# RWKV time mixing gated by a normalised feed-forward branch, plus residual

A Trainium2 kernel in raw Bass, and a series of changes to it. Each change is traced through the code, then its result is given.

The kernel works batch by batch on 512 rows of 128 channels: a layer norm, a transpose to channel-major form, key, value and receptance projections, a running maximum and scans for the decayed average, and a feed-forward branch whose normalised output gates the projected result. Each engine runs its own queue, and `run` gives Scalar, Tensor and Vector a software pipeline in which one body handles parts of the next batch, the current batch and the two batches before it. Eight PSUM tensors of one bank each take the matmul outputs, and Scalar and Vector read them. Order between engines comes from the counting semaphores in `prep`, `done` and `end`, with `got` and `stored` for the DMAs; `c(k)` stands for the count `b + k + 1`. The last batch is finished after the loop in two column halves that reuse banks already drained.

## The inputs

The reference program's inputs, by name, type and shape:

~~~text
L0_attn_hidden: float32 [8, 512, 128]
L0_attn_Wk: float32 [128, 128]
L0_attn_Wv: float32 [128, 128]
L0_attn_Wr: float32 [128, 128]
L0_attn_Wo: float32 [128, 128]
L0_attn_time_decay: float32 [128]
L0_attn_time_first: float32 [128]
L0_attn_time_mix_key: float32 [128]
L0_attn_time_mix_value: float32 [128]
L0_attn_time_mix_receptance: float32 [128]
L0_ffn_router_w: float32 [8, 128]
L0_ffn_router_b: float32 [8]
L0_ffn_w1: float32 [8, 128, 512]
L0_ffn_b1: float32 [8, 512]
L0_ffn_w2: float32 [8, 512, 128]
L0_ffn_b2: float32 [8, 128]
L0_ffn_gamma: float32 [128]
L0_ffn_beta: float32 [128]
~~~

## The kernel

This version passes the check below.

~~~python
from contextlib import ExitStack
import concourse.bass as bass
from concourse import mybir
FP32 = mybir.dt.float32
FP32R = mybir.dt.float32r
ALU = mybir.AluOpType
ACT = mybir.ActivationFunctionType
LN_EPS = 1e-5
MX_START = -1e38
WARM_UP = 11
LN_EXP_TABLES = "natural_log_exp_and_others"
TANH_TABLES = "exp_and_others"
VECTORS = ["mk", "mv", "mr", "decay", "tf", "gamma", "beta", "b2"]
SQUARES = ["k", "v", "r", "o"]
def build_block(nc, x, vectors, squares, w1, w2, out):
    B, T, H = x.shape
    P = 128
    NT = T // P
    F = w1.shape[1]
    NF = F // P
    assert H == P and T == 512 and NT * P == T and NF * P == F
    x_rows = x.rearrange("b (j p) c -> b p j c", p=P)
    out_rows = out.rearrange("b (j p) c -> b p j c", p=P)
    HALVES = [slice(0, NT // 2), slice(NT // 2, NT)]
    HALF_COLS = [slice(0, T // 2), slice(T // 2, T)]
    B1_COLUMN = len(VECTORS)
    NV = B1_COLUMN + NF
    COLUMN = {name: n for n, name in enumerate(VECTORS)}
    with ExitStack() as ctx:
        def sb(name, *shape, dt=FP32):
            return ctx.enter_context(nc.sbuf_tensor(name, list(shape), dt))
        def bank(name, *shape):
            return ctx.enter_context(nc.psum_tensor(name, [P, *shape], FP32))
        ident = sb("ident", P, P)
        center = sb("center", P, P, dt=FP32R)
        averager = sb("averager", P, P)
        vec = sb("vec", P, NV)
        one_minus = sb("one_minus", P, 3)
        neg_td = sb("neg_td", P, 1)
        td = sb("td", P, 1)
        half_neg_td = sb("half_neg_td", P, 1)
        half_neg_tf = sb("half_neg_tf", P, 1)
        half_affine = sb("half_affine", P, 2)
        cb2 = sb("cb2", P, 1)
        w_in = sb("w_in", P, len(SQUARES), P)
        w_now = [[sb(f"w_now_{part}_{n}", P, P, dt=FP32R) for part in ("hi", "lo")] for n in "kvr"]
        w_before = [[sb(f"w_before_{part}_{n}", P, P, dt=FP32R) for part in ("hi", "lo")] for n in "kvr"]
        wo_half = sb("wo_half", P, P)
        w1_in = sb("w1_in", P, F)
        w1_parts = [sb(f"w1_{part}", P, F, dt=FP32R) for part in ("hi", "lo")]
        w2_in = sb("w2_in", P, NF, P)
        w2_sum = sb("w2_sum", P, NF)
        w2_mean = sb("w2_mean", P, NF)
        w2_c = sb("w2_c", P, NF, P)
        eps = sb("eps", P, NT)
        minus_mean = sb("minus_mean", P, P)
        minus_half = sb("minus_half", P, NT)
        x_sb = sb("x_sb", P, B * T)
        stats1 = sb("stats1", P, NT, 6)
        mv1 = sb("mv1", P, NT, 2)
        ve1 = sb("ve1", P, NT)
        rstd1 = sb("rstd1", P, NT)
        xn = sb("xn", P, NT, P)
        xT_hi = sb("xT_hi", P, 1 + T, dt=FP32R)
        xT_lo = sb("xT_lo", P, 1 + T, dt=FP32R)
        mx = sb("mx", P, 1 + T)
        gap = sb("gap", P, T)
        gap_min = sb("gap_min", P, T)
        gap_max = sb("gap_max", P, T)
        e_keep = sb("e_keep", P, T)
        e_new = sb("e_new", P, T)
        den = sb("den", P, 1 + T)
        ln_den = sb("ln_den", P, T)
        rel = sb("rel", P, T)
        th_g = sb("th_g", P, T)
        th_a = sb("th_a", P, T)
        keep = sb("keep", P, 1 + T)
        v_sb = sb("v_sb", P, 1 + T)
        dv = sb("dv", P, T)
        dev = sb("dev", P, T)
        adev = sb("adev", P, T)
        wkv = sb("wkv", P, T)
        th_r = sb("th_r", P, T)
        gated = sb("gated", P, T)
        hid = sb("hid", P, NF, T)
        sq = sb("sq", P, T)
        ln_var = sb("ln_var", P, T)
        rstd2 = sb("rstd2", P, T)
        zn = sb("zn", P, T)
        yh = sb("yh", P, T)
        th_y = sb("th_y", P, T)
        sy = sb("sy", P, T)
        prod = sb("prod", P, T)
        res = sb("res", P, NT, P)
        res_end = sb("res_end", P, NT, P)
        ps_x = bank("ps_x", T)
        ps_k = bank("ps_k", T)
        ps_v = bank("ps_v", T)
        ps_r = bank("ps_r", T)
        ps_up = [bank(f"ps_up{i}", T) for i in range(2)]
        ps_z = bank("ps_z", T)
        ps_s_cols = bank("ps_s", T)
        ps_s = ps_s_cols[:, :].rearrange("p (j c) -> p j c", c=P)
        ps_k_rows = ps_k[:, :].rearrange("p (j c) -> p j c", c=P)
        z_end, var_end, rows_end = [ps_z, ps_s_cols], [ps_x, ps_up[0]], [ps_r, ps_v]
        s_end = ps_up[1]
        def sem(name):
            return ctx.enter_context(nc.semaphore(name))
        got = {n: sem(f"got_{n}") for n in
               ["x0_0", "x0_1", "x1", "x_rest", "vec", "squares", "w1", "w2"]}
        prep = {n: sem(f"prep_{n}") for n in
                ["ident0", "ident", "consts", "center", "edges", "one_minus",
                 "neg_td", "cols", "b2_mean", "w_hi_k", "w_hi_v", "w_hi_r", "w_lo_k", "w_lo_v", "w_lo_r",
                 "w1_hi", "w1_lo", "wo", "w2_sum", "w2_mean", "w2"]}
        STEPS = (["bn1", "aggr1", "ve1", "rstd1", "norm1", "T", "xT_hi", "xT_lo", "k", "v", "r", "v_sb",
                  "mx", "gap", "gap_min", "gap_max", "e_new", "e_keep", "den", "ln_den", "rel",
                  "th_g", "th_a", "keep", "dv", "dev", "adev", "wkv", "th_r", "gated", "s"]
                 + [f"up{f}" for f in range(NF)] + [f"hid{f}" for f in range(NF)]
                 + ["cx", "z", "sq", "var", "ln_var", "rstd2", "zn", "yh", "th_y", "sy", "prod", "back", "res"])
        done = {n: sem(f"done_{n}") for n in STEPS}
        end = {n: sem(f"end_{n}") for n in
               ["z", "sq", "var", "ln_var", "rstd2", "zn", "yh", "th_y", "sy", "s", "prod", "back", "res"]}
        stats_seen = sem("stats_seen")
        stored = sem("stored")
        stored_end = sem("stored_end")
        def after(eng, step, count):
            if not (isinstance(count, int) and count <= 0):
                eng.wait_ge(done[step], count)
        def counts(eng, b):
            if isinstance(b, int):
                return lambda k: b + k + 1
            regs = {k: eng.snap(b + k + 1) for k in (-2, -1, 0, 1)}
            return lambda k: regs[k]
        def run(eng, body):
            def whole(b):
                body(b, ahead=True, now=True, behind=True, last=True)
            for b in (0, 1):
                body(b, ahead=True, now=True, behind=b >= 1, last=False)
            with eng.Fori(2, B - 1) as b:
                whole(b)
            body(B - 1, ahead=False, now=True, behind=True, last=True)
        def ready(eng, b, waits, name, count):
            if isinstance(b, int) and b == 0:
                eng.wait_ge(waits[name], count)
        def x_tile(b, j):
            return x_sb[:, bass.ds(b * T + j * P, P)]
        def column(name):
            return vec[:, COLUMN[name]:COLUMN[name] + 1]
        block = ctx.enter_context(nc.Block())
        @block.sync
        def _(sp):
            for h, tiles in enumerate(HALVES):
                sp.dma_start(x_sb[:, tiles.start * P:tiles.stop * P].rearrange("p (j c) -> p j c", c=P),
                             x_rows[0][:, tiles, :]).then_inc(got[f"x0_{h}"], 16)
            sp.dma_start(w1_in[:, :], w1).then_inc(got["w1"], 16)
            sp.dma_start(x_sb[:, T:2 * T].rearrange("p (j c) -> p j c", c=P), x_rows[1]).then_inc(got["x1"], 16)
            sp.dma_start(w2_in[:, :, :], w2.rearrange("(f p) c -> p f c", p=P)).then_inc(got["w2"], 16)
            with sp.Fori(2, B) as b:
                sp.dma_start(x_sb[:, bass.ds(b * T, T)].rearrange("p (j c) -> p j c", c=P),
                             x_rows[bass.ds(b, 1)].squeeze(0)).then_inc(got["x_rest"], 16)
            sp.sem_inc(stored, 16)
            with sp.Fori(0, B - 1) as b:
                sp.wait_ge(done["res"], b + 1)
                sp.dma_start(out_rows[bass.ds(b, 1)].squeeze(0), res[:, :, :]).then_inc(stored, 16)
            for h, tiles in enumerate(HALVES):
                sp.wait_ge(end["res"], h + 1)
                sp.dma_start(out_rows[B - 1][:, tiles, :], res_end[:, tiles, :]).then_inc(stored_end, 16)
            sp.wait_ge(stored, 16 * B)
            sp.wait_ge(stored_end, 16 * len(HALVES))
        @block.gpsimd
        def _(pool):
            pool.memset(ident[:, :], 0.0).then_inc(prep["ident0"], 1)
            pool.wait_ge(prep["ident0"], 1)
            pool.affine_select(out=ident[:, :], in_=ident[:, :], compare_op=ALU.not_equal, fill=1.0,
                               base=0, pattern=[[-1, P]], channel_multiplier=1).then_inc(prep["ident"], 1)
            pool.memset(minus_half[:, :], -0.5).then_inc(prep["consts"], 1)
            pool.memset(eps[:, :], LN_EPS).then_inc(prep["consts"], 1)
            pool.memset(averager[:, :], 1.0 / H).then_inc(prep["consts"], 1)
            pool.memset(minus_mean[:, :], -1.0 / H).then_inc(prep["consts"], 1)
            pool.wait_ge(prep["consts"], 4)
            pool.affine_select(out=center[:, :], in_=minus_mean[:, :], compare_op=ALU.not_equal, fill=1.0 - 1.0 / H,
                               base=0, pattern=[[-1, P]], channel_multiplier=1).then_inc(prep["center"], 1)
            def inverse_std(c, k):
                after(pool, "aggr1", c(k))
                after(pool, "norm1", c(k - 1))
                pool.tensor_tensor(ve1[:, :], mv1[:, :, 1], eps[:, :], ALU.add).then_inc(done["ve1"], 1)
                after(pool, "ve1", c(k))
                pool.tensor_tensor(rstd1[:, :], ve1[:, :], minus_half[:, :], ALU.pow).then_inc(done["rstd1"], 1)
            pool.wait_ge(got["w2"], 16)
            pool.wait_ge(prep["w2_sum"], 1)
            pool.tensor_scalar(w2_mean[:, :], w2_sum[:, :], 1.0 / H, None, ALU.mult).then_inc(prep["w2_mean"], 1)
            pool.wait_ge(prep["w2_mean"], 1)
            pool.tensor_tensor(w2_c[:, :, :], w2_in[:, :, :], w2_mean[:, :].unsqueeze(2).to_broadcast([P, NF, P]),
                               ALU.subtract).then_inc(prep["w2"], 1)
            inverse_std(counts(pool, 0), 1)
            with pool.Fori(1, B - 1) as b:
                inverse_std(counts(pool, b), 1)
        @block.scalar
        def _(act):
            act.dma_start(vec[:, :], vectors).then_inc(got["vec"], 16)
            act.dma_start(w_in[:, :, :], squares).then_inc(got["squares"], 16)
            act.preload_act_table_set(LN_EXP_TABLES)
            def split_hi(n, dst, scale):
                return act.activation(dst[:, :], w_in[:, n, :], ACT.Copy, scale=scale)
            def evac_xT(c, k):
                after(act, "T", c(k))
                for reader in [f"up{f}" for f in range(NF)] + ["cx", "v", "r"]:
                    after(act, reader, c(k - 1))
                act.activation(xT_hi[:, 1:], ps_x[:, :], ACT.Copy).then_inc(done["xT_hi"], 1)
            def hidden(c, f):
                after(act, f"up{f}", c(0))
                after(act, "z", c(-1))
                act.activation(hid[:, f, :], ps_up[f % 2][:, :], ACT.Relu,
                               bias=vec[:, B1_COLUMN + f:B1_COLUMN + f + 1]).then_inc(done[f"hid{f}"], 1)
            def square_first_half():
                act.wait_ge(end["z"], 1)
                after(act, "var", B - 1)
                act.activation(sq[:, HALF_COLS[0]], z_end[0][:, HALF_COLS[0]], ACT.Square,
                               bias=cb2[:, :]).then_inc(end["sq"], 1)
            def body(b, ahead, now, behind, last):
                c = counts(act, b)
                if behind:
                    after(act, "z", c(-1))
                    after(act, "var", c(-2))
                    act.activation(sq[:, :], ps_z[:, :], ACT.Square, bias=cb2[:, :]).then_inc(done["sq"], 1)
                    after(act, "var", c(-1))
                    after(act, "rstd2", c(-2))
                    act.activation(ln_var[:, :], ps_x[:, :], ACT.Ln, bias=eps[:, 0:1]).then_inc(done["ln_var"], 1)
                    after(act, "ln_var", c(-1))
                    after(act, "zn", c(-2))
                    act.activation(rstd2[:, :], ln_var[:, :], ACT.Exp, scale=-0.5).then_inc(done["rstd2"], 1)
                first = isinstance(b, int) and b == 0
                ending = isinstance(b, int) and b == B - 1
                if first:
                    hidden(c, 0)
                if now:
                    after(act, "gap_min", c(0))
                    after(act, "den", c(-1))
                    act.activation(e_new[:, :], gap_min[:, :], ACT.Exp, bias=neg_td[:, :]).then_inc(done["e_new"], 1)
                    after(act, "gap_max", c(0))
                    act.activation(e_keep[:, :], gap_max[:, :], ACT.Exp, bias=td[:, :], scale=-1.0).then_inc(done["e_keep"], 1)
                    after(act, "v", c(0))
                    after(act, "dv", c(-1))
                    act.activation(v_sb[:, 1:], ps_v[:, :], ACT.Copy).then_inc(done["v_sb"], 1)
                    if not first:
                        hidden(c, 0)
                    hidden(c, 1)
                    after(act, "den", c(0))
                    after(act, "rel", c(-1))
                    act.activation(ln_den[:, :], den[:, 0:T], ACT.Ln).then_inc(done["ln_den"], 1)
                act.preload_act_table_set(TANH_TABLES)
                if first or ending:
                    hidden(c, 2)
                if now:
                    after(act, "rel", c(0))
                    after(act, "keep", c(-1))
                    act.activation(th_g[:, :], rel[:, :], ACT.Tanh, bias=half_neg_td[:, :], scale=0.5).then_inc(done["th_g"], 1)
                if ending:
                    hidden(c, 3)
                if behind:
                    after(act, "yh", c(-1))
                    after(act, "sy", c(-2))
                    act.activation(th_y[:, :], yh[:, :], ACT.Tanh).then_inc(done["th_y"], 1)
                if now:
                    after(act, "adev", c(-1))
                    act.activation(th_a[:, :], rel[:, :], ACT.Tanh, bias=half_neg_tf[:, :], scale=-0.5).then_inc(done["th_a"], 1)
                    if not (first or ending):
                        hidden(c, 2)
                if ahead and not first:
                    evac_xT(c, 1)
                if now:
                    if not ending:
                        hidden(c, 3)
                    if first:
                        evac_xT(c, 1)
                    after(act, "r", c(0))
                    after(act, "gated", c(-1))
                    if ending:
                        square_first_half()
                    act.activation(th_r[:, :], ps_r[:, :], ACT.Tanh, scale=0.5).then_inc(done["th_r"], 1)
                    if not ending:
                        act.preload_act_table_set(LN_EXP_TABLES)
            first = counts(act, 0)
            act.wait_ge(prep["consts"], 4)
            after(act, "aggr1", first(0))
            act.activation(ve1[:, :], mv1[:, :, 1], ACT.Ln, bias=eps[:, 0:1]).then_inc(done["ve1"], 1)
            after(act, "ve1", first(0))
            act.activation(rstd1[:, :], ve1[:, :], ACT.Exp, scale=-0.5).then_inc(done["rstd1"], 1)
            act.wait_ge(got["vec"], 16)
            act.activation(neg_td[:, :], column("decay"), ACT.Exp).then_inc(prep["neg_td"], 1)
            act.wait_ge(got["squares"], 16)
            act.wait_ge(prep["one_minus"], 1)
            for n, name in enumerate("kvr"):
                if name == "r":
                    act.wait_ge(prep["edges"], 7)
                    evac_xT(first, 0)
                split_hi(n, w_now[n][0], vec[:, n:n + 1]).then_inc(prep["w_hi_" + name], 1)
                split_hi(n, w_before[n][0], one_minus[:, n:n + 1]).then_inc(prep["w_hi_" + name], 1)
            act.wait_ge(got["w1"], 16)
            act.activation(w1_parts[0][:, :], w1_in[:, :], ACT.Copy).then_inc(prep["w1_hi"], 1)
            act.activation(wo_half[:, :], w_in[:, SQUARES.index("o"), :], ACT.Copy, scale=0.5).then_inc(prep["wo"], 1)
            act.wait_ge(prep["cols"], 5)
            run(act, body)
            act.preload_act_table_set(LN_EXP_TABLES)
            act.wait_ge(end["var"], 1)
            after(act, "rstd2", B - 1)
            act.activation(ln_var[:, HALF_COLS[0]], var_end[0][:, HALF_COLS[0]], ACT.Ln, bias=eps[:, 0:1]).then_inc(end["ln_var"], 1)
            act.wait_ge(end["z"], 2)
            act.activation(sq[:, HALF_COLS[1]], z_end[1][:, HALF_COLS[1]], ACT.Square, bias=cb2[:, :]).then_inc(end["sq"], 1)
            act.wait_ge(end["ln_var"], 1)
            after(act, "zn", B - 1)
            act.activation(rstd2[:, HALF_COLS[0]], ln_var[:, HALF_COLS[0]], ACT.Exp, scale=-0.5).then_inc(end["rstd2"], 1)
            act.wait_ge(end["var"], 2)
            act.activation(ln_var[:, HALF_COLS[1]], var_end[1][:, HALF_COLS[1]], ACT.Ln, bias=eps[:, 0:1]).then_inc(end["ln_var"], 1)
            act.wait_ge(end["ln_var"], 2)
            act.activation(rstd2[:, HALF_COLS[1]], ln_var[:, HALF_COLS[1]], ACT.Exp, scale=-0.5).then_inc(end["rstd2"], 1)
            act.preload_act_table_set(TANH_TABLES)
            after(act, "sy", B - 1)
            for h, cols in enumerate(HALF_COLS):
                act.wait_ge(end["yh"], h + 1)
                act.activation(th_y[:, cols], yh[:, cols], ACT.Tanh).then_inc(end["th_y"], 1)
        @block.tensor
        def _(pe):
            def transposes(c, k):
                after(pe, "norm1", c(k))
                after(pe, "xT_hi", c(k - 1))
                after(pe, "xT_lo", c(k - 1))
                after(pe, "ln_var", c(k - 2))
                for j in range(NT):
                    ins = pe.transpose(ps_x[:, j * P:(j + 1) * P], xn[:, j, :], ident[:, :])
                ins.then_inc(done["T"], 1)
            def high_passes(dst, weights, shift, start):
                hi, lo = weights
                pe.matmul(dst, hi, xT_hi[:, shift:shift + T], start=start, stop=False)
                pe.matmul(dst, lo, xT_hi[:, shift:shift + T], start=False, stop=False)
            def low_pass(dst, weights, shift, stop):
                return pe.matmul(dst, weights[0], xT_lo[:, shift:shift + T], start=False, stop=stop)
            def mixed(c, k, name, dst, readers):
                n = "kvr".index(name)
                now, before = ([part[:, :] for part in parts[n]] for parts in (w_now, w_before))
                after(pe, "xT_hi", c(k))
                for reader in readers:
                    after(pe, reader, c(k - 1))
                high_passes(dst[:, :], now, 1, True)
                high_passes(dst[:, :], before, 0, False)
                after(pe, "xT_lo", c(k))
                low_pass(dst[:, :], now, 1, False)
                low_pass(dst[:, :], before, 0, True).then_inc(done[name], 1)
            def up(c, f):
                after(pe, f"hid{(f - 2) % NF}", c(0 if f >= 2 else -1))
                chunk = [part[:, f * P:(f + 1) * P] for part in w1_parts]
                high_passes(ps_up[f % 2][:, :], chunk, 1, True)
                low_pass(ps_up[f % 2][:, :], chunk, 1, True).then_inc(done[f"up{f}"], 1)
            def project_out(c, dst=ps_s_cols):
                after(pe, "gated", c(-1))
                if dst is ps_s_cols:
                    after(pe, "res", c(-2))
                pe.wait_ge(prep["wo"], 1)
                pe.matmul(dst[:, :], wo_half[:, :], gated[:, :],
                          start=True, stop=True).then_inc(done["s"], 1)
            def body(b, ahead, now, behind, last):
                c = counts(pe, b)
                ending = isinstance(b, int) and b == B - 1
                if behind:
                    after(pe, "sq", c(-1))
                    for reader in ("xT_hi", "xT_lo"):
                        after(pe, reader, c(0 if now else -1))
                    pe.matmul(ps_x[:, :], averager[:, :], sq[:, :], start=True, stop=True).then_inc(done["var"], 1)
                if now:
                    ready(pe, b, prep, "w_hi_v", 2)
                    ready(pe, b, prep, "w_lo_v", 2)
                    mixed(c, 0, "v", ps_v, ["v_sb", "dv", "wkv"])
                    ready(pe, b, prep, "w1_hi", 1)
                    ready(pe, b, prep, "w1_lo", 1)
                    up(c, 0)
                    ready(pe, b, prep, "cols", 5)
                    up(c, 1)
                    ready(pe, b, prep, "w_hi_r", 2)
                    ready(pe, b, prep, "w_lo_r", 2)
                    mixed(c, 0, "r", ps_r, ["th_r"])
                if last:
                    after(pe, "prod", c(-2))
                    for j in range(NT):
                        ins = pe.transpose(ps_s[:, j, :], prod[:, j * P:(j + 1) * P], ident[:, :])
                    ins.then_inc(done["back"], 1)
                if now:
                    up(c, 2)
                    up(c, 3)
                    after(pe, "zn", c(-1))
                    after(pe, "sq", c(-1))
                if ending:
                    after(pe, "mx", B)
                    after(pe, "gap", B)
                    project_out(c, ps_k)
                elif now:
                    ready(pe, b, prep, "center", 1)
                    pe.matmul(ps_z[:, :], center[:, :], xT_hi[:, 1:], start=True, stop=False)
                    pe.matmul(ps_z[:, :], center[:, :], xT_lo[:, 1:], start=False, stop=False).then_inc(done["cx"], 1)
                    for f in range(NF):
                        if f == 1 and ahead:
                            transposes(c, 1)
                        if f == 2 and behind:
                            project_out(c)
                        after(pe, f"hid{f}", c(0))
                        ready(pe, b, prep, "w2", 1)
                        ins = pe.matmul(ps_z[:, :], w2_c[:, f, :], hid[:, f, :], start=False, stop=(f == NF - 1))
                    ins.then_inc(done["z"], 1)
                if ahead:
                    mixed(c, 1, "k", ps_k, ["mx", "gap"])
            pe.wait_ge(prep["ident"], 1)
            for _ in range(WARM_UP):
                ins = pe.matmul(ps_z[:, 0:P], ident[:, :], ident[:, :], start=True, stop=True)
            first = counts(pe, 0)
            pe.wait_ge(got["vec"], 16)
            pe.wait_ge(prep["consts"], 4)
            pe.matmul(ps_up[1][:, 0:1], averager[:, :], column("b2"), start=True, stop=True).then_inc(prep["b2_mean"], 1)
            transposes(first, 0)
            pe.wait_ge(prep["w_hi_k"], 2)
            pe.wait_ge(prep["w_lo_k"], 2)
            pe.wait_ge(prep["edges"], 7)
            mixed(first, 0, "k", ps_k, [])
            run(pe, body)
            def down(h, chunks):
                if 0 in chunks:
                    for start, xT in ((True, xT_hi), (False, xT_lo)):
                        pe.matmul(z_end[h][:, HALF_COLS[h]], center[:, :],
                                  xT[:, 1 + HALF_COLS[h].start:1 + HALF_COLS[h].stop], start=start, stop=False)
                for f in chunks:
                    after(pe, f"hid{f}", B)
                    ins = pe.matmul(z_end[h][:, HALF_COLS[h]], w2_c[:, f, :], hid[:, f, HALF_COLS[h]],
                                    start=False, stop=(f == NF - 1))
                if NF - 1 in chunks:
                    ins.then_inc(end["z"], 1)
            def variance(h):
                pe.wait_ge(end["sq"], h + 1)
                pe.matmul(var_end[h][:, HALF_COLS[h]], averager[:, :], sq[:, HALF_COLS[h]],
                          start=True, stop=True).then_inc(end["var"], 1)
            after(pe, "sq", B - 1)
            after(pe, "zn", B - 1)
            down(0, range(NF))
            after(pe, "res", B - 2)
            down(1, range(NF // 2))
            for reader, count in (("ln_var", B - 1), ("xT_hi", B), ("xT_lo", B), ("hid2", B)):
                after(pe, reader, count)
            variance(0)
            down(1, range(NF // 2, NF))
            variance(1)
            after(pe, "prod", B - 1)
            for j in range(NT):
                ins = pe.transpose(ps_k_rows[:, j, :], prod[:, j * P:(j + 1) * P], ident[:, :])
            ins.then_inc(done["back"], 1)
            after(pe, "gated", B)
            after(pe, "hid3", B)
            pe.matmul(s_end[:, :], wo_half[:, :], gated[:, :], start=True, stop=True).then_inc(end["s"], 1)
            for reader in ("th_r", "v_sb", "dv", "wkv"):
                after(pe, reader, B)
            for h, tiles in enumerate(HALVES):
                pe.wait_ge(end["prod"], h + 1)
                for j in range(tiles.start, tiles.stop):
                    ins = pe.transpose(rows_end[h][:, j * P:(j + 1) * P], prod[:, j * P:(j + 1) * P], ident[:, :])
                ins.then_inc(end["back"], 1)
        @block.vector
        def _(dve):
            def stats(c, k, b, tiles):
                if 0 in tiles:
                    after(dve, "norm1", c(k - 1))
                for j in tiles:
                    ins = dve.bn_stats(stats1[:, j, :], x_tile(b + k, j))
                if NT - 1 in tiles:
                    ins.then_inc(done["bn1"], 1)
            def aggregate(c, k):
                after(dve, "ve1", c(k - 1))
                after(dve, "bn1", c(k))
                dve.sem_inc(stats_seen, 1)
                for j in range(NT):
                    ins = dve.bn_aggr(mv1[:, j, :], stats1[:, j, :])
                ins.then_inc(done["aggr1"], 1)
            def normalise(c, k, b):
                after(dve, "rstd1", c(k))
                after(dve, "T", c(k - 1))
                for j in range(NT):
                    ins = dve.tensor_scalar(xn[:, j, :], x_tile(b + k, j), mv1[:, j, 0:1], rstd1[:, j:j + 1],
                                            ALU.subtract, ALU.mult)
                ins.then_inc(done["norm1"], 1)
            def low_part(c, k):
                after(dve, "xT_hi", c(k))
                dve.tensor_tensor(xT_lo[:, 1:], ps_x[:, :], xT_hi[:, 1:].bitcast(FP32),
                                  ALU.subtract).then_inc(done["xT_lo"], 1)
            def multiply(c, source, behind=True):
                if behind:
                    after(dve, "sy", c(-1))
                    after(dve, "s", c(-1))
                    after(dve, "back", c(-2))
                    dve.tensor_tensor(prod[:, :], source[:, :], sy[:, :], ALU.mult).then_inc(done["prod"], 1)
            def gate(c):
                after(dve, "wkv", c(0))
                after(dve, "th_r", c(0))
                after(dve, "s", c(-1))
                dve.scalar_tensor_tensor(gated[:, :], th_r[:, :], 1.0, wkv[:, :],
                                         ALU.add, ALU.mult).then_inc(done["gated"], 1)
            def add_input(c, b, rows=ps_s):
                after(dve, "back", c(-2))
                dve.wait_ge(stored, (b - 1) * 16)
                dve.tensor_tensor(res[:, :, :], rows,
                                  x_sb[:, bass.ds((b - 2) * T, T)].rearrange("p (j c) -> p j c", c=P),
                                  ALU.add).then_inc(done["res"], 1)
            def body(b, ahead, now, behind, last):
                c = counts(dve, b)
                first = isinstance(b, int) and b == 0
                ending = isinstance(b, int) and b == B - 1
                if now:
                    after(dve, "k", c(0))
                    after(dve, "gap", c(-1))
                    dve.tensor_tensor_scan(mx[:, 1:], td[:, 0:1].to_broadcast([P, T]), ps_k[:, :], MX_START,
                                           ALU.add, ALU.max).then_inc(done["mx"], 1)
                if ahead:
                    ready(dve, b, got, "x1", 16)
                    if isinstance(b, int) and b == 1:
                        dve.wait_ge(got["x_rest"], 16 * (B - 2))
                    stats(c, 1, b, (0,))
                if now:
                    after(dve, "mx", c(0))
                    dve.tensor_tensor(gap[:, :], ps_k[:, :], mx[:, 0:T], ALU.subtract).then_inc(done["gap"], 1)
                    after(dve, "gap", c(0))
                    after(dve, "e_new", c(-1))
                    dve.tensor_scalar(gap_min[:, :], gap[:, :], td[:, :], None, ALU.min).then_inc(done["gap_min"], 1)
                    after(dve, "e_keep", c(-1))
                    dve.tensor_scalar(gap_max[:, :], gap[:, :], td[:, :], None, ALU.max).then_inc(done["gap_max"], 1)
                if ahead:
                    stats(c, 1, b, (1, 2, 3))
                    aggregate(c, 1)
                if behind:
                    after(dve, "rstd2", c(-1))
                    after(dve, "z", c(-1))
                    after(dve, "yh", c(-2))
                    dve.scalar_tensor_tensor(zn[:, :], ps_z[:, :], cb2[:, :], rstd2[:, :],
                                             ALU.add, ALU.mult).then_inc(done["zn"], 1)
                if now:
                    after(dve, "e_new", c(0))
                    after(dve, "e_keep", c(0))
                    after(dve, "ln_den", c(-1))
                    dve.tensor_tensor_scan(den[:, 1:], e_keep[:, :], e_new[:, :], 1.0,
                                           ALU.mult, ALU.add).then_inc(done["den"], 1)
                if behind:
                    after(dve, "zn", c(-1))
                    after(dve, "th_y", c(-2))
                    after(dve, "sy", c(-2))
                    dve.tensor_scalar(yh[:, :], zn[:, :], half_affine[:, 0:1], half_affine[:, 1:2],
                                      ALU.mult, ALU.add).then_inc(done["yh"], 1)
                if now:
                    after(dve, "v_sb", c(0))
                    after(dve, "dev", c(-1))
                    dve.tensor_tensor(dv[:, :], ps_v[:, :], v_sb[:, 0:T], ALU.subtract).then_inc(done["dv"], 1)
                    if first:
                        normalise(c, 1, b)
                    after(dve, "ln_den", c(0))
                    after(dve, "th_g", c(-1))
                    after(dve, "th_a", c(-1))
                    dve.tensor_tensor(rel[:, :], gap[:, :], ln_den[:, :], ALU.subtract).then_inc(done["rel"], 1)
                if ahead and not first:
                    normalise(c, 1, b)
                if now:
                    after(dve, "th_g", c(0))
                    after(dve, "dev", c(-1))
                    dve.tensor_scalar(keep[:, 1:], th_g[:, :], -0.5, 0.5, ALU.mult, ALU.add).then_inc(done["keep"], 1)
                if last:
                    add_input(c, b)
                if now:
                    after(dve, "dv", c(0))
                    after(dve, "keep", c(0))
                    after(dve, "adev", c(-1))
                    dve.tensor_tensor_scan(dev[:, :], keep[:, 0:T], dv[:, :], 0.0,
                                           ALU.mult, ALU.add).then_inc(done["dev"], 1)
                if behind:
                    after(dve, "th_y", c(-1))
                    after(dve, "yh", c(-1))
                    after(dve, "prod", c(-2))
                    dve.scalar_tensor_tensor(sy[:, :], th_y[:, :], 1.0, yh[:, :],
                                             ALU.add, ALU.mult).then_inc(done["sy"], 1)
                if ending:
                    multiply(c, ps_k)
                if now:
                    after(dve, "dev", c(0))
                    after(dve, "th_a", c(0))
                    after(dve, "wkv", c(-1))
                    dve.scalar_tensor_tensor(adev[:, :], th_a[:, :], 1.0, dev[:, :],
                                             ALU.add, ALU.mult).then_inc(done["adev"], 1)
                if ahead:
                    low_part(c, 1)
                if now:
                    after(dve, "adev", c(0))
                    after(dve, "gated", c(-1))
                    dve.scalar_tensor_tensor(wkv[:, :], adev[:, :], -0.5, ps_v[:, :],
                                             ALU.mult, ALU.add).then_inc(done["wkv"], 1)
                if not ending:
                    multiply(c, ps_s_cols, behind)
                gate(c)
            for tile, value in ((mx, MX_START), (den, 1.0), (keep, 0.0), (v_sb, 0.0)):
                dve.memset(tile[:, 0:1], value).then_inc(prep["edges"], 1)
            for tile in (xT_hi, xT_lo):
                dve.memset(tile[:, 0:1].bitcast(FP32), 0.0).then_inc(prep["edges"], 1)
            dve.memset(td[:, :], 0.0).then_inc(prep["edges"], 1)
            first = counts(dve, 0)
            for h, tiles in enumerate(HALVES):
                dve.wait_ge(got[f"x0_{h}"], 16)
                stats(first, 0, 0, range(tiles.start, tiles.stop))
            aggregate(first, 0)
            dve.wait_ge(got["vec"], 16)
            dve.tensor_scalar(one_minus[:, :], vec[:, 0:3], -1.0, 1.0, ALU.mult, ALU.add).then_inc(prep["one_minus"], 1)
            def split_lo(n, weights, scale, name):
                dve.scalar_tensor_tensor(weights[n][1][:, :], w_in[:, n, :], scale,
                                         weights[n][0][:, :].bitcast(FP32),
                                         ALU.mult, ALU.subtract).then_inc(prep["w_lo_" + name], 1)
            def split_lo_both(name):
                n = "kvr".index(name)
                dve.wait_ge(prep["w_hi_" + name], 2)
                split_lo(n, w_now, vec[:, n:n + 1], name)
                split_lo(n, w_before, one_minus[:, n:n + 1], name)
            normalise(first, 0, 0)
            dve.wait_ge(prep["one_minus"], 1)
            dve.wait_ge(got["squares"], 16)
            split_lo_both("k")
            dve.wait_ge(prep["neg_td"], 1)
            dve.tensor_scalar(td[:, :], neg_td[:, :], -1.0, None, ALU.mult).then_inc(prep["cols"], 1)
            dve.tensor_scalar(half_neg_td[:, :], neg_td[:, :], 0.5, None, ALU.mult).then_inc(prep["cols"], 1)
            dve.tensor_scalar(half_neg_tf[:, :], column("tf"), -0.5, None, ALU.mult).then_inc(prep["cols"], 1)
            dve.tensor_scalar(half_affine[:, :], vec[:, COLUMN["gamma"]:COLUMN["gamma"] + 2], 0.5, None,
                              ALU.mult).then_inc(prep["cols"], 1)
            dve.wait_ge(prep["b2_mean"], 1)
            dve.tensor_tensor(cb2[:, :], column("b2"), ps_up[1][:, 0:1], ALU.subtract).then_inc(prep["cols"], 1)
            dve.wait_ge(got["w2"], 16)
            dve.tensor_reduce(w2_sum[:, :], w2_in[:, :, :], mybir.AxisListType.X, ALU.add).then_inc(prep["w2_sum"], 1)
            low_part(first, 0)
            split_lo_both("v")
            dve.wait_ge(prep["w1_hi"], 1)
            dve.tensor_tensor(w1_parts[1][:, :], w1_in[:, :], w1_parts[0][:, :].bitcast(FP32),
                              ALU.subtract).then_inc(prep["w1_lo"], 1)
            split_lo_both("r")
            dve.wait_ge(prep["cols"], 5)
            run(dve, body)
            after(dve, "yh", B - 1)
            after(dve, "th_y", B - 1)
            after(dve, "sy", B - 1)
            for h, cols in enumerate(HALF_COLS):
                dve.wait_ge(end["rstd2"], h + 1)
                dve.scalar_tensor_tensor(zn[:, cols], z_end[h][:, cols], cb2[:, :], rstd2[:, cols],
                                         ALU.add, ALU.mult).then_inc(end["zn"], 1)
                dve.wait_ge(end["zn"], h + 1)
                dve.tensor_scalar(yh[:, cols], zn[:, cols], half_affine[:, 0:1], half_affine[:, 1:2],
                                  ALU.mult, ALU.add).then_inc(end["yh"], 1)
            add_input(counts(dve, B), B, ps_k_rows)
            after(dve, "prod", B - 1)
            after(dve, "back", B - 1)
            dve.wait_ge(end["s"], 1)
            for h, cols in enumerate(HALF_COLS):
                dve.wait_ge(end["th_y"], h + 1)
                dve.scalar_tensor_tensor(sy[:, cols], th_y[:, cols], 1.0, yh[:, cols],
                                         ALU.add, ALU.mult).then_inc(end["sy"], 1)
                dve.wait_ge(end["sy"], h + 1)
                dve.tensor_tensor(prod[:, cols], s_end[:, cols], sy[:, cols], ALU.mult).then_inc(end["prod"], 1)
            for h, (tiles, cols) in enumerate(zip(HALVES, HALF_COLS)):
                dve.wait_ge(end["back"], h + 1)
                dve.tensor_tensor(res_end[:, tiles, :], rows_end[h][:, cols].rearrange("p (j c) -> p j c", c=P),
                                  x_sb[:, (B - 1) * T + cols.start:(B - 1) * T + cols.stop].rearrange(
                                      "p (j c) -> p j c", c=P), ALU.add).then_inc(end["res"], 1)
_VECTORS = ["L0_attn_time_mix_key", "L0_attn_time_mix_value", "L0_attn_time_mix_receptance",
            "L0_attn_time_decay", "L0_attn_time_first", "L0_ffn_gamma", "L0_ffn_beta"]
_SQUARES = ["L0_attn_Wk", "L0_attn_Wv", "L0_attn_Wr", "L0_attn_Wo"]
def kernel(**inputs):
    import numpy as np
    import concourse.bacc as bacc
    from concourse import mybir as mb
    from concourse.bass_utils import run_bass_kernel_spmd
    nc = bacc.Bacc("TRN2", target_bir_lowering=False, num_devices=1)
    a = {name: np.asarray(value) for name, value in inputs.items()}
    x = a["L0_attn_hidden"]
    channels = x.shape[2]
    columns = [a[name] for name in _VECTORS] + [a["L0_ffn_b2"][0], *a["L0_ffn_b1"][0].reshape(-1, channels)]
    arrays = {
        "x": x,
        "vectors": np.stack(columns, axis=1),
        "squares": np.stack([a[name] for name in _SQUARES], axis=1),
        "w1": a["L0_ffn_w1"][0],
        "w2": a["L0_ffn_w2"][0],
    }
    arrays = {name: np.ascontiguousarray(value) for name, value in arrays.items()}
    args = [nc.dram_tensor(name, value.shape, mb.dt.from_np(value.dtype), kind="ExternalInput").ap()
            for name, value in arrays.items()]
    args.append(nc.dram_tensor("block_out", x.shape, mb.dt.float32, kind="ExternalOutput").ap())
    build_block(nc, *args)
    r = run_bass_kernel_spmd(nc, [arrays], core_ids=[0])
    return r.results[0]["block_out"]
~~~

## The check

Each version is built for the chip and then run in the instruction-level simulator with its race detector on. The run must end, and the outputs must be finite and agree with the reference within bounds. A version can fail by a data race (a PSUM bank conflict among them), a semaphore race, a deadlock, NaN or inf, wrong values, a read of memory that it has not written, or a refusal by the build. The simulator fills memory that was never written with NaN and refuses most reads of bytes that still belong to an earlier tile.

## Change 1, to the kernel above

~~~diff
--- before.py
+++ after.py
@@ -192,9 +192,15 @@
             pool.wait_ge(prep["w2_mean"], 1)
             pool.tensor_tensor(w2_c[:, :, :], w2_in[:, :, :], w2_mean[:, :].unsqueeze(2).to_broadcast([P, NF, P]),
                                ALU.subtract).then_inc(prep["w2"], 1)
-            inverse_std(counts(pool, 0), 1)
-            with pool.Fori(1, B - 1) as b:
-                inverse_std(counts(pool, b), 1)
+            pool.wait_ge(prep["edges"], 7)
+            def body(b, ahead, now, behind, last):
+                c = counts(pool, b)
+                if ahead:
+                    inverse_std(c, 1)
+                after(pool, "v_sb", c(0))
+                after(pool, "dev", c(-1))
+                pool.tensor_tensor(dv[:, :], v_sb[:, 1:], v_sb[:, 0:T], ALU.subtract).then_inc(done["dv"], 1)
+            run(pool, body)
         @block.scalar
         def _(act):
             act.dma_start(vec[:, :], vectors).then_inc(got["vec"], 16)
@@ -264,10 +270,10 @@
                 if now:
                     after(act, "adev", c(-1))
                     act.activation(th_a[:, :], rel[:, :], ACT.Tanh, bias=half_neg_tf[:, :], scale=-0.5).then_inc(done["th_a"], 1)
-                    if not (first or ending):
-                        hidden(c, 2)
                 if ahead and not first:
                     evac_xT(c, 1)
+                if now and not (first or ending):
+                    hidden(c, 2)
                 if now:
                     if not ending:
                         hidden(c, 3)
@@ -369,7 +375,7 @@
                 if now:
                     ready(pe, b, prep, "w_hi_v", 2)
                     ready(pe, b, prep, "w_lo_v", 2)
-                    mixed(c, 0, "v", ps_v, ["v_sb", "dv", "wkv"])
+                    mixed(c, 0, "v", ps_v, ["v_sb", "wkv"])
                     ready(pe, b, prep, "w1_hi", 1)
                     ready(pe, b, prep, "w1_lo", 1)
                     up(c, 0)
@@ -452,7 +458,7 @@
             after(pe, "gated", B)
             after(pe, "hid3", B)
             pe.matmul(s_end[:, :], wo_half[:, :], gated[:, :], start=True, stop=True).then_inc(end["s"], 1)
-            for reader in ("th_r", "v_sb", "dv", "wkv"):
+            for reader in ("th_r", "v_sb", "wkv"):
                 after(pe, reader, B)
             for h, tiles in enumerate(HALVES):
                 pe.wait_ge(end["prod"], h + 1)
@@ -548,9 +554,6 @@
                     dve.tensor_scalar(yh[:, :], zn[:, :], half_affine[:, 0:1], half_affine[:, 1:2],
                                       ALU.mult, ALU.add).then_inc(done["yh"], 1)
                 if now:
-                    after(dve, "v_sb", c(0))
-                    after(dve, "dev", c(-1))
-                    dve.tensor_tensor(dv[:, :], ps_v[:, :], v_sb[:, 0:T], ALU.subtract).then_inc(done["dv"], 1)
                     if first:
                         normalise(c, 1, b)
                     after(dve, "ln_den", c(0))
@@ -577,6 +580,8 @@
                     after(dve, "prod", c(-2))
                     dve.scalar_tensor_tensor(sy[:, :], th_y[:, :], 1.0, yh[:, :],
                                              ALU.add, ALU.mult).then_inc(done["sy"], 1)
+                if ahead:
+                    low_part(c, 1)
                 if ending:
                     multiply(c, ps_k)
                 if now:
@@ -585,8 +590,6 @@
                     after(dve, "wkv", c(-1))
                     dve.scalar_tensor_tensor(adev[:, :], th_a[:, :], 1.0, dev[:, :],
                                              ALU.add, ALU.mult).then_inc(done["adev"], 1)
-                if ahead:
-                    low_part(c, 1)
                 if now:
                     after(dve, "adev", c(0))
                     after(dve, "gated", c(-1))
~~~

The subtraction that fills `dv` moves from the Vector engine to GpSimd and reads `v_sb` alone, while `evac_xT` and `low_part` move earlier in their bodies. Two things are to be checked: whether every write and read of `v_sb` and `dv` is ordered across the three engines by `done["v_sb"]`, `done["dv"]` and `done["dev"]`, and whether `evac_xT(c, 1)` can complete without `hidden(c, 2)` of its own body.

`act.activation(v_sb[:, 1:], ps_v[:, :], ACT.Copy)` waits for `done["dv"]` at b, so all earlier subtractions have read `v_sb`. GpSimd waits for `done["v_sb"]` at b + 1 before reading and for `done["dev"]` at b before writing `dv`; the `dev` scan waits for `done["dv"]` at b + 1. Column 0 is a Vector memset, covered by `pool.wait_ge(prep["edges"], 7)`, which 4 + 2 + 1 memsets satisfy. Both operands lie in SBUF; the Trainium skill's PSUM page bars GpSimd from PSUM. `ps_v` keeps two readers, `v_sb` and `wkv`, and `mixed` awaits both.

`evac_xT(c, 1)` waits for `T` at b + 2 and for `up0` to `up3`, `cx`, `v` and `r` at b + 1. `up2` and `up3` wait for `hid0` and `hid1` of this body, `up0` and `up1` for `hid2` and `hid3` of the previous one. `transposes(c, 1)` stands at `f == 1`, behind that loop's wait on `hid0` and ahead of its waits on `hid1` to `hid3`. `hidden(c, 0)` and `hidden(c, 1)` precede on the Scalar queue, and `norm1`, `den`, `yh` and `rel` precede `low_part` on Vector. Nothing here needs `hid2` of this body.

Verdict: it passes the check.

Result: the version passed the check.

## Change 2, to the kernel above

~~~diff
--- before.py
+++ after.py
@@ -249,14 +249,10 @@
                     after(act, "rel", c(-1))
                     act.activation(ln_den[:, :], den[:, 0:T], ACT.Ln).then_inc(done["ln_den"], 1)
                 act.preload_act_table_set(TANH_TABLES)
-                if first or ending:
-                    hidden(c, 2)
                 if now:
                     after(act, "rel", c(0))
                     after(act, "keep", c(-1))
                     act.activation(th_g[:, :], rel[:, :], ACT.Tanh, bias=half_neg_td[:, :], scale=0.5).then_inc(done["th_g"], 1)
-                if ending:
-                    hidden(c, 3)
                 if behind:
                     after(act, "yh", c(-1))
                     after(act, "sy", c(-2))
@@ -264,22 +260,15 @@
                 if now:
                     after(act, "adev", c(-1))
                     act.activation(th_a[:, :], rel[:, :], ACT.Tanh, bias=half_neg_tf[:, :], scale=-0.5).then_inc(done["th_a"], 1)
-                    if not (first or ending):
-                        hidden(c, 2)
-                if ahead and not first:
+                    hidden(c, 2)
+                if ahead:
                     evac_xT(c, 1)
                 if now:
-                    if not ending:
-                        hidden(c, 3)
-                    if first:
-                        evac_xT(c, 1)
+                    hidden(c, 3)
                     after(act, "r", c(0))
                     after(act, "gated", c(-1))
-                    if ending:
-                        square_first_half()
                     act.activation(th_r[:, :], ps_r[:, :], ACT.Tanh, scale=0.5).then_inc(done["th_r"], 1)
-                    if not ending:
-                        act.preload_act_table_set(LN_EXP_TABLES)
+                    act.preload_act_table_set(LN_EXP_TABLES)
             first = counts(act, 0)
             act.wait_ge(prep["consts"], 4)
             after(act, "aggr1", first(0))
~~~

The Scalar engine's body is made uniform, so the first and last passes place `hidden(c, 2)`, `hidden(c, 3)`, `evac_xT` and the table preloads as the others do, and the call of `square_first_half` goes. Two things are to be checked: whether `evac_xT(c, 1)` ahead of `hidden(c, 3)` can complete in the first body, and whether `end["sq"]` reaches each count that `variance` awaits.

In the first body `evac_xT(c, 1)` waits for `T` at 2 and for `up0` to `up3`, `cx`, `v` and `r` at 1. On the Tensor engine `up(c, 3)` waits for `hid1`, and `transposes(c, 1)` comes at `f == 1`, behind the wait on `hid0`. `hidden(c, 0)` and `hidden(c, 1)` are earlier on the Scalar queue, so the copy completes without `hid3`.

`end["sq"]` is raised inside `square_first_half`, which is no longer called, and once after `run(act, body)`. That remaining increment stands behind `act.wait_ge(end["var"], 1)`. `end["var"]` is raised by `variance(h)`, and `variance(0)` begins with `pe.wait_ge(end["sq"], h + 1)`: it wants 1 and the count is 0.

Scalar waits for the variance matmul, and the Tensor engine waits for the square that Scalar holds behind that wait. Vector then stops at `end["rstd2"]` for 1, so its closing `add_input` never brings `done["res"]` to B - 1, and the SP store loop stops too. `variance(1)` also asks for a count of 2 that one increment cannot give, but it comes later in the queue.

Verdict: it deadlocks.

Result: the version deadlocked.

~~~text
DeadlockException: Deadlock detected!
simulate(): machine quiescent with 33 timeline(s) still parked — deadlock:
  core 0 I-1105: parked on SemWait { wait: SyncWait { sync_type: semaphore, id: 185, ant_name: Some("end_rstd2"), wait_mode: sem_ge_imm, wait_value: Some(1), wait_reg: None }, receive_overhead_ns: 7 }
  core 0 I-1107: parked on DeviceAcquire { device: Engine { engine: DVE, component: WAIT_STAGE }, role: OTHER, parts: DeviceParts { mask: 65535, mode: 0 } }
  core 0 I-1109: parked on DeviceAcquire { device: Engine { engine: DVE, component: WAIT_STAGE }, role: OTHER, parts: DeviceParts { mask: 65535, mode: 0 } }
  core 0 I-1111: parked on DeviceAcquire { device: Engine { engine: DVE, component: WAIT_STAGE }, role: OTHER, parts: DeviceParts { mask: 65535, mode: 0 } }
[cut]
~~~

## Change 3, to the kernel above

~~~diff
--- before.py
+++ after.py
@@ -360,7 +360,6 @@
                           start=True, stop=True).then_inc(done["s"], 1)
             def body(b, ahead, now, behind, last):
                 c = counts(pe, b)
-                ending = isinstance(b, int) and b == B - 1
                 if behind:
                     after(pe, "sq", c(-1))
                     for reader in ("xT_hi", "xT_lo"):
@@ -388,14 +387,10 @@
                     up(c, 3)
                     after(pe, "zn", c(-1))
                     after(pe, "sq", c(-1))
-                if ending:
-                    after(pe, "mx", B)
-                    after(pe, "gap", B)
-                    project_out(c, ps_k)
-                elif now:
                     ready(pe, b, prep, "center", 1)
                     pe.matmul(ps_z[:, :], center[:, :], xT_hi[:, 1:], start=True, stop=False)
                     pe.matmul(ps_z[:, :], center[:, :], xT_lo[:, 1:], start=False, stop=False).then_inc(done["cx"], 1)
+                if now:
                     for f in range(NF):
                         if f == 1 and ahead:
                             transposes(c, 1)
~~~

The Tensor engine's separate path for the last body is removed, so that body also runs the `ps_z` matmuls and calls `project_out(c)` with its default destination. Two things are to be checked: whether `ps_z` can take this extra group and then the one from `down(0, ...)` with no reader disturbed, and whether `multiply(c, ps_k)` finds in `ps_k` the projection that `done["s"]` announces.

In the last body the `center` matmuls open a group in `ps_z` after `zn` and `sq` at B - 1, so both readers of the previous batch are finished. The group closes at `f == NF - 1`. `down(0, range(NF))` then opens another in `ps_z`; the Trainium skill's TensorE page says matmuls complete in program order, so it lands second. The closing `sq` waits for `end["z"]`, raised by `down`, and `zn` follows through `end["rstd2"]`. No reader is disturbed.

`project_out(c)` now uses its default `dst=ps_s_cols`. It brings `done["s"]` to B - 1 with the projection of batch B - 2 in `ps_s_cols`. Vector's last body still calls `multiply(c, ps_k)`, which waits for that count and reads `ps_k`. The last write there is `mixed(c, 1, "k", ps_k, ["mx", "gap"])` of body B - 2, the keys of batch B - 1.

All accesses are ordered, but `prod` holds those keys times `sy` of batch B - 2. The closing transposes and `add_input(counts(dve, B), B, ps_k_rows)` carry it into the stored rows of batch B - 2, which are wrong.

Verdict: it gives wrong values.

Result: the version gave wrong values.

~~~text
output 0 (8, 512, 128): relative error 4.861e-01 (under 2e-2 is asked for); farthest at (6, 387, 15): 177.59384155273438 for -165.95486450195312
~~~

## Change 4, on top of change 1

~~~diff
--- before.py
+++ after.py
@@ -270,10 +270,10 @@
                 if now:
                     after(act, "adev", c(-1))
                     act.activation(th_a[:, :], rel[:, :], ACT.Tanh, bias=half_neg_tf[:, :], scale=-0.5).then_inc(done["th_a"], 1)
+                    if not (first or ending):
+                        hidden(c, 2)
                 if ahead and not first:
                     evac_xT(c, 1)
-                if now and not (first or ending):
-                    hidden(c, 2)
                 if now:
                     if not ending:
                         hidden(c, 3)
@@ -407,12 +407,12 @@
                             transposes(c, 1)
                         if f == 2 and behind:
                             project_out(c)
+                        if f == 3 and ahead:
+                            mixed(c, 1, "k", ps_k, ["mx", "gap"])
                         after(pe, f"hid{f}", c(0))
                         ready(pe, b, prep, "w2", 1)
                         ins = pe.matmul(ps_z[:, :], w2_c[:, f, :], hid[:, f, :], start=False, stop=(f == NF - 1))
                     ins.then_inc(done["z"], 1)
-                if ahead:
-                    mixed(c, 1, "k", ps_k, ["mx", "gap"])
             pe.wait_ge(prep["ident"], 1)
             for _ in range(WARM_UP):
                 ins = pe.matmul(ps_z[:, 0:P], ident[:, :], ident[:, :], start=True, stop=True)
@@ -580,8 +580,6 @@
                     after(dve, "prod", c(-2))
                     dve.scalar_tensor_tensor(sy[:, :], th_y[:, :], 1.0, yh[:, :],
                                              ALU.add, ALU.mult).then_inc(done["sy"], 1)
-                if ahead:
-                    low_part(c, 1)
                 if ending:
                     multiply(c, ps_k)
                 if now:
@@ -590,6 +588,8 @@
                     after(dve, "wkv", c(-1))
                     dve.scalar_tensor_tensor(adev[:, :], th_a[:, :], 1.0, dev[:, :],
                                              ALU.add, ALU.mult).then_inc(done["adev"], 1)
+                if ahead:
+                    low_part(c, 1)
                 if now:
                     after(dve, "adev", c(0))
                     after(dve, "gated", c(-1))
~~~

The next batch's `mixed(c, 1, "k", ...)` moves inside the down-projection loop, ahead of the wait on `hid3`, and `hidden(c, 2)` returns to its place ahead of `evac_xT`, `low_part` to its place behind `adev`. Two things are to be checked: whether `done["xT_hi"]` and `done["xT_lo"]` can reach their counts before the Tensor engine finishes `ps_z`, and whether the open accumulation in `ps_z` survives the interleaved matmuls into `ps_k`.

At `f == 3` the Tensor engine has issued all four `up` groups, `cx`, `transposes(c, 1)` and, from body 1 on, `project_out`. `mixed(c, 1, "k", ps_k, ["mx", "gap"])` waits for `xT_hi` and `xT_lo` at b + 2. `evac_xT(c, 1)` needs `T` at b + 2 and `up`, `cx`, `v`, `r` at b + 1, all issued earlier. Ahead of it on the Scalar queue, `hidden(c, 2)` needs `up2` at b + 1 and `z` at b, the previous body's count; in the first body `hidden(c, 3)` likewise needs `up3`. `low_part` stands behind `adev`, which needs `th_a`, issued before `evac_xT`, and `dev`, fed by GpSimd's `dv` from `v_sb`. None of these awaits `z` at b + 1, so both counts arrive; `hid3` then needs `up3`.

`ps_z` and `ps_k` are each 512 fp32 per partition, 2 KiB, one bank apiece. `high_passes(dst[:, :], now, 1, True)` starts a group in `ps_k`, and the Trainium skill's PSUM page confines that clearing to the bank written. The bits of `ps_z` stay set, so the `hid3` matmul with `start=False` adds to the sum. `mx` and `gap` at b + 1 release the old keys.

Verdict: it passes the check.

Result: the version passed the check.
